# A change to a kernel

A Trainium2 kernel in raw Bass. Each change is traced through the code before it is run; then its result is given, and at the end why.

## The inputs

The reference program's inputs, by name, type and shape:

~~~text
L0_attn_query: float32 [1, 1024, 256]
L0_attn_kv_k: float32 [32, 128, 256]
L0_attn_kv_v: float32 [32, 128, 256]
L0_attn_Wq: float32 [256, 256]
L0_attn_Wo: float32 [256, 256]
L0_ffn_router_w: float32 [8, 256]
L0_ffn_w1: float32 [8, 256, 64]
L0_ffn_w2: float32 [8, 64, 256]
L0_ffn_w3: float32 [8, 256, 64]
L0_c: float32 [1, 256]
L0_wmod: float32 [256, 1536]
L1_attn_key: float32 [2, 256, 256]
L1_attn_value: float32 [2, 256, 256]
L1_attn_Wqkv: float32 [768, 256]
L1_attn_Wproj: float32 [256, 256]
L1_attn_bproj: float32 [256]
L1_ffn_ln1_w: float32 [256]
L1_ffn_ln2_w: float32 [256]
L1_ffn_wq: float32 [256, 2048]
L1_ffn_wk: float32 [256, 2048]
L1_ffn_wv: float32 [256, 2048]
L1_ffn_wo: float32 [2048, 256]
L1_ffn_gate_w: float32 [16, 256]
L1_ffn_eg_w: float32 [16, 176, 256]
L1_ffn_eu_w: float32 [16, 176, 256]
L1_ffn_ed_w: float32 [16, 256, 176]
L1_ffn_sg_w: float32 [352, 256]
L1_ffn_su_w: float32 [352, 256]
L1_ffn_sd_w: float32 [256, 352]
L1_c: float32 [1, 256]
L1_wmod: float32 [256, 1536]
~~~

## The kernel

This version passes the check below. Parts that the changes do not touch are left out, as marked.

~~~python
from contextlib import ExitStack
import numpy as np
import concourse.bass as bass
from concourse import mybir
F32 = mybir.dt.float32
BF16 = mybir.dt.bfloat16
F32R = mybir.dt.float32r
ALU = mybir.AluOpType
ACT = mybir.ActivationFunctionType
AX = mybir.AxisListType
P = 128
T = 1024
TT = T // P
# ... lines 14 to 16 left out
HD = 16
# ... lines 18 to 49 left out
class Merge:
# ... lines 51 to 54 left out
    def __init__(self, room, psum, ident, o_dram, den_dram, o_stored, o_full, o_out, s1_free, chunks, o, w_dram, gate, x, bias_dram=None):
        self.psum, self.ident, self.o_dram, self.den_dram, self.w_dram = psum, ident, o_dram, den_dram, w_dram
# ... lines 57 to 129 left out
    def add_den(self, pool, n):
        rows = self.den_rows(n)
        pool.wait_ge(self.den_loaded[n], 16 * (1 + n))
        for g in (1, 2, 3):
# ... lines 134 to 136 left out
            pool.tensor_tensor(self.den[rows, n, :], first, self.den4[rows, n, g, :], ALU.add).then_inc(self.den_steps[n], 1)
        pool.wait_ge(self.den_steps[n], 3)
    def add_sums(self, pool, n, strips):
        rows, c = self.rows(n), self.PARTS[n][2]
        pool.wait_ge(self.sums_loaded[n], 64 * (1 + n))
        for g in strips:
# ... lines 143 to 145 left out
            pool.tensor_tensor(self.o[rows, c, :], first, self.o4[rows, c, g, :], ALU.add).then_inc(self.sum_steps[n], 1)
# ... lines 147 to 165 left out
    def add_bias(self, pool, i):
        pool.tensor_tensor(self.x[:, 4 * i:4 * i + 4, :], self.x[:, 4 * i:4 * i + 4, :],
                           self.bias[:, :].unsqueeze(1).broadcast_to([P, 4, D]), ALU.add).then_inc(self.bias_done, 1)
        pool.wait_ge(self.bias_done, i + 1)
    def select(self, dve):
        by_strip = self.ident[:, :].rearrange("p (g r) -> p r g", r=32)
        for n in range(2):
            dve.tensor_reduce(self.w_direct[:, n, D:D + 1], by_strip[:, HD:HD + 1, :], AX.X, ALU.add).then_inc(self.sel_ready, 1)
# ... lines 174 to 181 left out
    def add_out(self, dve, k):
        bank = k % 4
# ... lines 184 to 186 left out
        if self.is_pair(k):
            i = k - self.PAIRS
            dve.wait_ge(self.out_free, 8 + 2 * i + 2 if i < 2 else 2 * i + 2)
            dve.tensor_tensor(self.x[:, 2 * i:2 * i + 2, :], self.x[:, 2 * i:2 * i + 2, :],
                              self.psum[:, bank, :].rearrange("p (a n) -> p a n", n=D), ALU.add).then_inc(self.out_free, 1)
# ... lines 192 to 197 left out
        dve.scalar_tensor_tensor(self.x[:, t, :], self.psum[:, bank, 0:D], self.rec_token[:, k:k + 1], self.x[:, t, :],
                                 ALU.mult, ALU.add).then_inc(self.out_free, 1)
# ... lines 200 to 206 left out
        bank = k % 4
# ... lines 208 to 229 left out
class Attention:
    def __init__(self, nc, ctx, psum, ident, ident_bf, tag, nkt, nb, o_dram, k_dram=None, v_dram=None, v_sb=None):
        self.nc, self.psum, self.ident, self.ident_bf, self.nkt, self.nb = nc, psum, ident, ident_bf, nkt, nb
        self.k_dram, self.v_dram, self.v_sb, self.o_dram = k_dram, v_dram, v_sb, o_dram
        self.per_strip = nkt * P // 2
        self.steps = nkt // 2
# ... lines 236 to 258 left out
        self.one = sb("one", [P, 1], F32)
# ... lines 260 to 275 left out
        self.table_loaded = sem("table_loaded")
# ... lines 277 to 329 left out
    def split_first_keys(self, pool):
        for piece in range(self.nch):
            cols = slice(piece * 512, (piece + 1) * 512)
            pool.wait_ge(self.k_first[piece], 32)
            pool.tensor_tensor(self.k_rows[:, 0, cols], self.k_in[:, cols], self.zeros[:, 0:1].broadcast_to([P, 512]),
                               ALU.add).then_inc(self.k_high, 1)
# ... lines 336 to 341 left out
    def high_keys(self, pool, h):
        pool.wait_ge(self.k_loaded, 96 * h)
        pool.tensor_tensor(self.k_rows[:, h % self.nb, :], self.k_in[:, :], self.zeros[:, 0:1].broadcast_to([P, self.per_strip]),
                           ALU.add).then_inc(self.k_high, 1)
# ... lines 346 to 356 left out
    def copy_v(self, pool, h):
# ... lines 358 to 366 left out
        pool.tensor_tensor(self.v_ext[:, b, :, 0:HD], v, z, ALU.add).then_inc(self.v_ready, 1)
# ... lines 368 to 383 left out
    def make_pick(self, dve):
        dve.wait_ge(self.pick_set, 1)
        one = self.ident[0:HD, 0:HD].unsqueeze(1)
        high = self.pick[:, 0, :].rearrange("p (g r) -> p g r", r=32)[:, :, 0:HD]
        low = self.pick[:, 1, :].rearrange("p (g r) -> p g r", r=STRIP)[:, :, HD:2 * HD]
        dve.tensor_copy(high, one.broadcast_to([HD, 4, HD])).then_inc(self.pick_ready, 1)
        dve.tensor_copy(low, one.broadcast_to([HD, 2, HD])).then_inc(self.pick_ready, 1)
# ... lines 391 to 397 left out
    def run(self, block, load_q, load_kr, q_loads, merge, projection, stats, front=None, weights=None, low_weights=None):
        psum, nkt, nb, steps, groups, group, us = self.psum, self.nkt, self.nb, self.steps, self.groups, self.group, self.us
# ... lines 400 to 481 left out
        def _(pool):
            def split_max(u):
# ... lines 484 to 494 left out
                pool.tensor_tensor(bf[:, :, :, MROW], neg, zero, ALU.add).then_inc(self.max_steps, 1)
# ... lines 496 to 498 left out
                pool.tensor_tensor(bf[:, :, :, MROW + 1], rest, zero, ALU.add).then_inc(self.max_steps, 1)
# ... lines 500 to 518 left out
            done = self.early
            for u in range(us):
# ... lines 521 to 546 left out
                for h in range(done, heads_split(u)):
# ... lines 548 to 550 left out
                done = heads_split(u)
# ... lines 552 to 554 left out
        def _(pe):
# ... lines 556 to 587 left out
            def turn_maxima(u):
# ... lines 589 to 595 left out
                for t in range(4):
                    parts = self.max_bf[:, u % 2, t, :, :].rearrange("p s r -> p (s r)")
                    mm = pe.matmul(psum[0:QMAX_ROWS, bank, t * P:(t + 1) * P], parts[:, 0:QMAX_ROWS], self.ident_bf[:, :], start=False, stop=(t == 3))
# ... lines 599 to 638 left out
            def slot_long(u, g):
# ... lines 640 to 647 left out
                else:
                    keep_busy(pe, psum, self.ident_bf, 8)
# ... lines 650 to 656 left out
                else:
                    keep_busy(pe, psum, self.ident_bf, 8)
                for k in steps_here[1:]:
                    merge.product(pe, k)
            def slot_short(u, g):
# ... lines 662 to 677 left out
                else:
                    keep_busy(pe, psum, self.ident_bf, 16)
# ... lines 680 to 692 left out
            else:
# ... lines 694 to 697 left out
                keep_busy(pe, psum, self.ident_bf, 14, 3)
# ... lines 699 to 701 left out
            for n in range(ahead):
                t = n + values_ahead
                first_wait(n)
                if n >= 2:
                    filling = front.filling(n) if front is not None else 0 if t < projection.tiles else 6
                    keep_busy(pe, psum, self.ident_bf, filling, 2 * (n % 2))
# ... lines 708 to 734 left out
            keep_busy(pe, psum, self.ident_bf, 45, 6)
        @block.vector
        def _(dve):
            def first_pass_chunk(n):
                u, c = n // steps, n % steps
                if self.nch == 1:
# ... lines 741 to 743 left out
                    dve.tensor_reduce(self.neg_max[:, u % 2, c:c + 1], psum[:, 2 * (n % 2):2 * (n % 2) + 2, :], AX.XY, ALU.max,
# ... lines 745 to 748 left out
                dve.tensor_reduce(self.max_part[:, u % 2, qt, ch:ch + 1],
                                  psum[:, 2 * (n % 2):2 * (n % 2) + 2, :], AX.XY, ALU.max).then_inc(self.s1_free, 1)
                if c == steps - 1:
# ... lines 752 to 754 left out
                    dve.tensor_reduce(self.neg_max[:, u % 2, :], self.max_part[:, u % 2, :, :], AX.X, ALU.max,
# ... lines 756 to 791 left out
        def _(act):
# ... lines 793 to 801 left out
            def load_table():
                act.wait_ge(self.zeros_ready, 1)
                act.activation(self.one[:, :], self.zeros[:, 0:1], ACT.Exp).then_inc(self.table_loaded, 1)
# ... lines 805 to 828 left out
            act.wait_ge(self.table_loaded, 1)
            put_row(0)
            for u in range(us):
                for j in range(nkt):
# ... lines 833 to 840 left out
                    act.activation(self.probs[:, p % self.pring, :], psum[:, self.bank_of(self.filling(j)), :],
                                   ACT.Exp).then_inc(self.exp_done, 1)
            if self.long:
                take_sums(us - 1)
            act.activation(self.one[:, :], self.zeros[:, 0:1], ACT.Sqrt).then_inc(self.table_loaded, 1)
            act.wait_ge(self.table_loaded, 2)
# ... lines 847 to 885 left out
class Front:
    COL_BANK = 6
    ROWS = ((6, 0, 2, 5), (7, 0, 5, 5), (8, 0, 3, 7), (9, 0, 4, 7), (11, 1, 0, 6), (12, 1, 1, 6), (13, 1, 2, 4), (14, 1, 5, 4), (16, 1, 3, 7), (17, 1, 4, 7))
    def __init__(self, room, psum, space, ident, ident_bf, mod_col, mod_row, gates, x, h_t, wq):
        self.psum, self.ident, self.ident_bf, self.mod_col, self.mod_row, self.gates = psum, ident, ident_bf, mod_col, mod_row, gates
# ... lines 891 to 912 left out
        self.exp_ready, self.silu_steps, self.ones_ready, self.wide_ready = (sem(n) for n in ("exp_ready", "silu_steps", "ones_ready", "wide_ready"))
        self.root_table, self.id_cast = sem("root_table"), sem("id_cast")
        self.cols_full, self.cols_taken, self.later_full, self.later_taken = (sem(n) for n in ("cols_full", "cols_taken", "later_full", "later_taken"))
        self.steps, self.var_ready, self.std_ready, self.rstd_ready = (sem(n) for n in ("steps", "var_ready", "std_ready", "rstd_ready"))
# ... lines 917 to 920 left out
    def register(self, block, attention, c_dram, wmod_dram, ident_dram, x_dram, extra_dram, extra, wq_dram):
# ... lines 922 to 945 left out
        def _(pe):
            pe.wait_ge(self.ones_ready, 1)
            keep_busy(pe, self.psum, self.ones_bf, 120)
# ... lines 949 to 965 left out
            keep_busy(pe, self.psum, self.ones_bf, 10)
            pe.wait_ge(self.wq_loaded, 16)
        @block.vector
        def _(dve):
            done = [0]
            def step(ins, n=1):
                done[0] += n
                ins.then_inc(self.steps, 1)
                dve.wait_ge(self.steps, done[0])
            dve.memset(self.ones_bf[:, :], 1.0).then_inc(self.ones_ready, 1)
            dve.memset(self.ones[:, :], 1.0).then_inc(self.ones_ready, 1)
            dve.wait_ge(self.exp_ready, 1)
            dve.tensor_scalar(self.c_exp[:, :], self.c_exp[:, :], 1.0, None, ALU.add).then_inc(self.silu_steps, 1)
# ... lines 979 to 988 left out
            step(ins, TT)
            for t in range(TT - 1):
                dve.bn_aggr(self.mv[:, t, :], self.stats[:, t, :]).then_inc(self.steps, 1)
            step(dve.bn_aggr(self.mv[:, TT - 1, :], self.stats[:, TT - 1, :]), TT)
            dve.tensor_scalar(self.var[:, :], self.mv[:, :, 1], LN_EPS, None, ALU.add).then_inc(self.var_ready, 1)
            dve.wait_ge(self.std_ready, 1)
            step(dve.reciprocal(self.rstd[:, :], self.var[:, :]))
# ... lines 996 to 1003 left out
            dve.tensor_scalar(self.mod_col[:, 2:4], self.psum[:, self.COL_BANK, 2:4], 1.0, None, ALU.add).then_inc(self.cols_taken, 1)
            dve.wait_ge(self.cols_taken, 2)
            for i in range(2):
                dve.wait_ge(self.turned_x, 4 * i + 4)
                dve.tensor_scalar(self.h_t[:, 1, i * 512:(i + 1) * 512], self.psum[:, 2 + i, :], self.mod_col[:, 3:4], self.mod_col[:, 1:2],
                                  ALU.mult, ALU.add).then_inc(self.h_dve, 1)
        @block.scalar
        def _(act):
            act.wait_ge(self.c_loaded, 16)
            act.activation(self.c_exp[:, :], self.c[:, :], ACT.Exp, scale=-1.0).then_inc(self.exp_ready, 1)
            act.wait_ge(self.exp_ready, 1)
# ... lines 1015 to 1022 left out
            act.activation(self.ident_bf[:, :], self.ident[:, :], ACT.Copy).then_inc(self.id_cast, 1)
# ... lines 1024 to 1046 left out
        _, layer, v, bank = self.ROWS[at]
# ... lines 1048 to 1083 left out
    def take_columns(self, dve):
        dve.wait_ge(self.diagonals, 1)
        dve.tensor_reduce(self.mod_col[:, 4:12], self.mod_flat[:, :, :].rearrange("p a (c n) -> p (a c) n", n=P), AX.X,
                          ALU.add).then_inc(self.columns, 1)
        dve.wait_ge(self.columns, 1)
    def make_gates(self, pool, spare):
# ... lines 1090 to 1094 left out
        pool.tensor_scalar(spare[:, :], spare[:, :], -1.0, None, ALU.add).then_inc(self.gate_steps, 1)
# ... lines 1096 to 1107 left out
def keep_busy(pe, psum, ident_bf, n, bank=7):
    for _ in range(n):
        pe.matmul(psum[:, bank, 0:P], ident_bf[:, :], ident_bf[:, :], start=True, stop=True)
class Normal:
# ... lines 1112 to 1119 left out
        self.steps, self.var_ready, self.std_ready, self.rstd_ready, self.shift_ready = (
            r.sem(n) for n in ("steps", "var_ready", "std_ready", "rstd_ready", "shift_ready"))
# ... lines 1122 to 1127 left out
    def register(self, block, psum, x, stats, ident, ident_bf, scale_col, bias_col, h_t, loads=(), behind=20):
        mv, var, std, rstd, shift, xn = self.mv, self.var, self.std, self.rstd, self.shift, self.xn
        steps, var_ready, std_ready, rstd_ready, shift_ready = self.steps, self.var_ready, self.std_ready, self.rstd_ready, self.shift_ready
# ... lines 1131 to 1136 left out
        def _(dve):
# ... lines 1138 to 1140 left out
            dve.tensor_scalar(var[:, :], mv[:, :, 1], LN_EPS, None, ALU.add).then_inc(var_ready, 1)
# ... lines 1142 to 1147 left out
            for half in range(2):
                dve.wait_ge(turned, 4 * half + 4)
                dve.tensor_scalar(h_t[:, 1, half * 512:(half + 1) * 512], psum[:, 2 + half, :], scale_col[:, 1:2], bias_col[:, 1:2],
                                  ALU.mult, ALU.add).then_inc(h_dve, 1)
            dve.wait_ge(h_dve, 2)
        @block.tensor
        def _(pe):
            keep_busy(pe, psum, ident_bf, 32)
# ... lines 1156 to 1163 left out
            keep_busy(pe, psum, ident_bf, behind)
# ... lines 1165 to 1178 left out
    def __init__(self, room, psum, h_t, w, names, highs, lows, v_sb=None, whole=None):
        self.whole = whole
        self.psum, self.h_t, self.w, self.names, self.highs, self.lows, self.v_sb = psum, h_t, w, names, highs, lows, v_sb
# ... lines 1182 to 1201 left out
        mm = pe.matmul(self.psum[:, 4 + n % 4, :], self.w[:, k, i, c * P:(c + 1) * P], self.h_t[:, k, half * 512:(half + 1) * 512],
                       start=(k == 0), stop=(k == DC - 1))
# ... lines 1204 to 1244 left out
                act.activation(self.highs[i][:, c, half * 512:(half + 1) * 512], self.psum[:, 4 + n % 4, :], ACT.Copy,
                               scale=0.25 if i == 0 else 1.0).then_inc(self.high_done, 1)
    def values(self, act):
        for t in range(self.tiles):
            act.wait_ge(self.v_full, t + 1)
            act.activation(self.v_sb[:, :, t, :], self.psum[:, 4 + t % 4, 0:D].rearrange("p (h d) -> p h d", d=HD),
                           ACT.Copy).then_inc(self.v_taken, 1)
    def low_parts(self, dve, chunks):
        for n, (i, c, half) in enumerate(self.pieces):
            if c not in chunks:
                continue
            cut = slice(half * 512, (half + 1) * 512)
            dve.wait_ge(self.high_done, n + 1)
            dve.scalar_tensor_tensor(self.lows[i][:, c, cut], self.psum[:, 4 + n % 4, :], 0.25 if i == 0 else 1.0, self.highs[i][:, c, cut],
                                     ALU.mult, ALU.subtract).then_inc(self.low_done, 1)
def rank_experts(dve, scores, n_exp, s, above, rank, best, e, steps, done, less_ready):
    def step(ins):
        done[0] += 1
        ins.then_inc(steps, 1)
        dve.wait_ge(steps, done[0])
    step(dve.tensor_copy(s[:, :, :].rearrange("p t e -> p (t e)"), scores))
    step(dve.tensor_reduce(best[:, :], s[:, :, :], AX.X, ALU.max))
    dve.tensor_tensor(e[:, :, :], s[:, :, :], best[:, :].unsqueeze(2).broadcast_to([P, TT, n_exp]),
                      ALU.subtract).then_inc(less_ready, 1)
    for e_at in range(n_exp):
        for lo, hi, op in ((0, e_at, ALU.is_ge), (e_at, n_exp, ALU.is_gt)):
            if lo < hi:
# ... lines 1272 to 1284 stand in the diff
    step(dve.tensor_reduce(total[:, :], e[:, :, :], AX.X, ALU.add))
    step(dve.reciprocal(total[:, :], total[:, :]))
    dve.tensor_tensor(e[:, :, :], e[:, :, :], total[:, :].unsqueeze(2).broadcast_to([P, TT, n_exp]),
                      ALU.mult).then_inc(cw_ready, 1)
def experts_low(nc, psum, h_t, h_bf, scale_col, bias_col, weights, ident, ident_bf, gate, x, stats):
    ff, hid, n_exp, top = 64, 512, 8, 2
    mt = hid // P
    with ExitStack() as ctx:
        normal = Normal(Room(nc, ctx, "n1", CLEARED))
        r = Room(nc, ctx, "low", CLEARED)
        s = r.sb("s", [P, TT, n_exp])
        above = r.sb("above", [P, TT, n_exp, n_exp])
        rank = r.sb("rank", [P, TT, n_exp])
        best = r.sb("best", [P, TT])
        e = r.sb("e", [P, TT, n_exp])
        total = r.sb("total", [P, TT])
        one = r.sb("one", [P, 2])
        w_router, w_bf, w2 = weights.router, weights.up, weights.down
        x1 = r.sb("x1", [P, 2, hid], BF16)
        x3 = r.sb("x3", [P, 2, hid], BF16)
        act1 = r.sb("act1", [P, 2, hid], BF16)
        hid_bf = r.sb("hid_bf", [P, 2, hid], BF16)
        hid_w = r.sb("hid_w", [P, 2, hid])
        hid_parts = r.sb("hid_parts", [P, 2, 2, mt, P], F32R)
        add = r.sb("add", [P, 2, 2 * D])
        s_full, steps, less_ready, exp_ready, cw_ready, one_set, table_loaded = (
            r.sem(n) for n in ("s_full", "steps", "less_ready", "exp_ready", "cw_ready", "one_set", "table_loaded"))
        full, x1_done, x3_done, silu_done = (r.sem(n) for n in ("full", "x1_done", "x3_done", "silu_done"))
# ... lines 1313 to 1315 left out
        normal.register(block, psum, x, stats, ident, ident_bf, scale_col, bias_col, h_t, behind=0)
# ... lines 1317 to 1323 left out
        def _(pe):
# ... lines 1325 to 1351 left out
            for t in range(TT):
                if t % 4 == 0:
                    normal.half_ready(pe, t // 4)
                for k in range(DC):
                    mm = pe.matmul(psum[:, 0, t * n_exp:(t + 1) * n_exp], h_t[:, k, t * P:(t + 1) * P], w_router[:, k, :],
                                   start=(k == 0), stop=(k == DC - 1))
            mm.then_inc(s_full, 1)
            up(0)
            up(1)
            keep_busy(pe, psum, ident_bf, 50)
# ... lines 1362 to 1369 left out
        def _(act):
# ... lines 1371 to 1386 left out
            act.activation(one[:, 1:2], one[:, 0:1], ACT.Exp).then_inc(table_loaded, 1)
            act.wait_ge(less_ready, 1)
            act.activation(e[:, :, :], e[:, :, :], ACT.Exp).then_inc(exp_ready, 1)
# ... lines 1390 to 1398 left out
            act.activation(one[:, 1:2], one[:, 0:1], ACT.Sqrt).then_inc(table_loaded, 1)
            act.wait_ge(table_loaded, 2)
        @block.vector
        def _(dve):
            def weigh(t):
                dve.wait_ge(silu_done, t + 1)
                dve.wait_ge(x3_done, t + 1)
                dve.tensor_tensor(hid_bf[:, t % 2, :], act1[:, t % 2, :], x3[:, t % 2, :], ALU.mult).then_inc(hid_done, 1)
                dve.wait_ge(hid_done, t + 1)
                if t >= 2:
                    dve.wait_ge(turned, t - 1)
                dve.tensor_tensor(hid_w[:, t % 2, :].rearrange("p (e f) -> p e f", f=ff), hid_bf[:, t % 2, :].rearrange("p (e f) -> p e f", f=ff),
                                  e[:, t, :].unsqueeze(2).broadcast_to([P, n_exp, ff]), ALU.mult).then_inc(hw_done, 1)
            def low(t):
                dve.wait_ge(hid_hi, t + 1)
                dve.tensor_tensor(hid_parts[:, t % 2, 1, :, :].rearrange("p m n -> p (m n)"), psum[:, turned_bank(t), :],
                                  hid_parts[:, t % 2, 0, :, :].rearrange("p m n -> p (m n)"), ALU.subtract).then_inc(hid_lo, 1)
            def add_pair(i):
                dve.wait_ge(y_full, 2 * i + 2)
                if i >= 2:
                    dve.wait_ge(x_done, i - 1)
                dve.tensor_tensor(add[:, i % 2, :].rearrange("p (a n) -> p a n", n=D),
                                  psum[:, y_bank(i), :].rearrange("p (a n) -> p a n", n=D),
                                  gate.unsqueeze(1).broadcast_to([P, 2, D]), ALU.mult).then_inc(add_done, 1)
                dve.wait_ge(add_done, i + 1)
                dve.tensor_tensor(x[:, 2 * i:2 * i + 2, :], x[:, 2 * i:2 * i + 2, :],
                                  add[:, i % 2, :].rearrange("p (a n) -> p a n", n=D), ALU.add).then_inc(x_done, 1)
            def statistics(i):
                dve.wait_ge(x_done, i + 1)
                for t in (2 * i, 2 * i + 1):
                    dve.bn_stats(stats[:, t, :], x[:, t, :]).then_inc(stats_done, 1)
            dve.memset(one[:, 0:1], 0.0).then_inc(one_set, 1)
            for i in range(2):
                normal.half_ready(dve, i)
                dve.tensor_copy(h_bf[:, :, i * 512:(i + 1) * 512], h_t[:, :, i * 512:(i + 1) * 512]).then_inc(cast, 1)
# ... lines 1434 to 1440 stand in the diff
                if t > 0:
                    low(t - 1)
                if t >= 3 and t % 2 == 1:
                    add_pair((t - 3) // 2)
            low(TT - 1)
            for i in range(TT // 2 - 1):
                statistics(i)
            add_pair(TT // 2 - 1)
            statistics(TT // 2 - 1)
            dve.wait_ge(stats_done, TT)
            dve.wait_ge(cast, 2)
FH, FD = 16, 128
EXPERTS, TOP, HIDDEN = 16, 6, 176
SHARED = 2 * HIDDEN
UNITS = EXPERTS * HIDDEN + SHARED
UT = -(-UNITS // P)
PARTS = [(0, 0), (0, 1), (1, 0)]
FF_SCALE = 1.0 / float(np.sqrt(np.float32(FD)))
class WideWeights:
    def __init__(self, nc, ctx, qk_dram, wv_dram, wo_dram):
        def sb(name, shape, dt=F32):
            return ctx.enter_context(nc.sbuf_tensor(f"wide_{name}", shape, dt))
        self.qk_dram, self.wv_dram, self.wo_dram = qk_dram, wv_dram, wo_dram
        self.wn = wn = 2 * DC * FD
        self.qk_in, self.wv_in, self.wo_in = sb("qk_in", [P, wn]), sb("wv_in", [P, wn]), sb("wo_in", [P, D])
        self.wqk = sb("wqk", [P, 2, 2, wn], F32R)
        self.wv = sb("wv", [P, 1, 2, wn], F32R)
        self.wo = sb("wo", [P, 2, 2, D], F32R)
# ... lines 1469 to 1480 left out
    def split_first(self, pool, n):
# ... lines 1482 to 1489 left out
        pool.tensor_tensor(parts[:, par, 0, :], src[:, :], self.zero[:, :].broadcast_to([P, size]), ALU.add).then_inc(self.high, 1)
# ... lines 1491 to 1493 left out
def wide_attention(nc, psum, x, stats, scale_row, bias_row, scale_col, weights, mask_dram, ident, ident_bf, x2, rstd2, loads):
# ... lines 1495 to 1501 left out
    slots = TT
# ... lines 1503 to 1505 left out
    with ExitStack() as ctx:
# ... lines 1507 to 1521 left out
        one = r.sb("one", [P, 1])
# ... lines 1523 to 1527 left out
        steps, var_ready, std_ready, centred, y_ready, squared, rstd_ready = (
            r.sem(n) for n in ("steps", "var_ready", "std_ready", "centred", "y_ready", "squared", "rstd_ready"))
        even_ready, odd_ready, turned_t, table_loaded = (r.sem(n) for n in ("even_ready", "odd_ready", "turned_t", "table_loaded"))
# ... lines 1531 to 1542 left out
        def walk(eng, slot):
            many = 4 * slots
            for p in range(head_slots):
                slot(0, p, many)
            with eng.Fori(0, iters - 1) as it:
                for p in range(head_slots, 2 * slots + head_slots):
                    slot(it, p, many)
            for p in range(head_slots, 2 * slots + 7):
                slot(iters - 1, p, 2 * slots)
        def tile_of(p, n):
            return (p // slots, p % slots) if 0 <= p < n else None
        def piece_in(p, n):
            piece = plan.get(p % (2 * slots))
            if piece is None:
                return None
            r, h = p // (2 * slots), 2 * (p // (2 * slots)) + piece[1]
            return (ahead + r * pieces + order[piece], piece[0], h, piece[2]) if h * slots < n else None
# ... lines 1560 to 1565 left out
        turned_head = slots + slots // 2
# ... lines 1567 to 1570 left out
        def bank7(p, n):
            h, i, whole = p // slots, p % slots, 0 <= p < n
# ... lines 1573 to 1594 left out
        def _(pool):
            def split(it, n, each, parts, par, src, size, loaded, hi, lo, used):
                pool.wait_ge(loaded, it * (16 * each) + 16 * (n + 1 - each))
                pool.wait_ge(*used)
                pool.tensor_tensor(parts[:, par, 0, :], src[:, :], zero[:, :].broadcast_to([P, size]), ALU.add).then_inc(hi, 1)
# ... lines 1600 to 1607 left out
            def split_wo(it, h):
                split(it, h, 2, wo, h % 2, wo_in, D, wo_loaded, wo_hi, wo_lo,
                      (wo_full, it * slots + 4 * (h - 1)))
# ... lines 1611 to 1619 left out
        def _(pe):
# ... lines 1621 to 1642 left out
            def scores(it, h, i):
                par, n = h % 2, (i + 1) * P
                if 8 * h + i >= 2:
                    pe.wait_ge(exp_done, it * (2 * slots) + (slots * h + i - 1))
# ... lines 1647 to 1653 left out
            def turn(it, h, i):
                pe.wait_ge(exp_done, it * (2 * slots) + (slots * h + i + 1))
                for part in range(turned_banks(i)):
                    if h > 0 or i > 4 * part:
                        pe.wait_ge(pt_lo, it * (2 * turned_head) + (turned_to(h, i - 1, part) if i > 4 * part else turned_to(h - 1, slots - 1, part)))
# ... lines 1659 to 1662 left out
            def times_v(it, h, half):
                par = h % 2
                if h > 0 or half > 0:
                    pe.wait_ge(wo_taken, it * (2 * slots) + (slots * h + 4 * half))
                pe.wait_ge(pt_lo, it * (2 * turned_head) + turned_to(h, 4 * half + 3, half))
                pe.wait_ge(proj_lo, it * pieces + pieces_to("v", h, 1 + 2 * half))
                n = 4 * (half + 1)
                for j in range(n):
                    lo = max(0, (j - 4 * half) * P)
                    mm = product(psum[:, 7, lo:512], lambda a: v[:, a, j, par, :], lambda b: p_t[half][:, b, j, lo:512], j == 0, j == n - 1)
                mm.then_inc(av_full, 1)
            def times_wo(it, h, pair):
                par = h % 2
                if pair % 2 == 0:
                    pe.wait_ge(ao_lo, it * 4 + (2 * h + pair // 2 + 1))
                else:
                    pe.wait_ge(wo_taken, it * (2 * slots) + (slots * h + 2 * pair))
                if pair == 0:
                    pe.wait_ge(wo_lo, it * 2 + (h + 1))
                for n in range(2):
                    at = (2 * (pair % 2) + n) * P
                    mm = product(psum[:, 7, n * D:(n + 1) * D], lambda a: ao[:, a, at:at + P], lambda b: wo[:, par, b, :], True, True)
                mm.then_inc(wo_full, 1)
            def slot(it, p, n):
                tile, piece, past, use = tile_of(p, n), piece_in(p, n), tile_of(p - 2, n), bank7(p, n)
                if tile:
                    scores(it, *tile)
                if use and use[1] == "av":
                    times_v(it, use[0], use[2])
                if piece:
                    project(it, *piece)
# ... lines 1694 to 1699 stand in the diff
                if t % 2 == 0:
                    pe.wait_ge(even_ready, t // 2 + 1)
                else:
                    pe.wait_ge(odd_ready, t // 2 + 1)
                for c in range(DC):
                    mm = pe.transpose(psum[:, 2 * c + t // 4, (t % 4) * P:(t % 4 + 1) * P], xn[:, t, c * P:(c + 1) * P], ident[:, :])
                mm.then_inc(turned_t, 1)
            keep_busy(pe, psum, ident_bf, 25)
            pe.wait_ge(t_lo, DC)
            for n, what in enumerate("qk"):
                project(0, n, what, 0, 0, 6 + n)
            pe.wait_ge(t_lo, 2 * DC)
            walk(pe, slot)
            keep_busy(pe, psum, ident_bf, 15, 4)
        def piece_of(what, h, at, part):
            if what == "v":
                return v[:, part, 2 * at:2 * at + 2, :, :].rearrange("p t h n -> p (t h n)")
            return (q_t if what == "q" else k_t)[:, h % 2, part, at * 512:(at + 1) * 512]
        def turned_of(i, bank, part):
            return p_t[i // 4][:, part, 4 * bank:min(4 * bank + 4, i + 1), (i % 4) * P:(i % 4 + 1) * P]
        def turned_from(i, bank):
            n = min(4, i + 1 - 4 * bank)
            return psum[:, 4 + bank, 0:n * P].rearrange("p (j n) -> p j n", n=P)
        @block.scalar
        def _(act):
            def take_projection(it, count, what, h, at, bank=6):
                act.wait_ge(proj_full, it * pieces + (count + 1))
                act.activation(piece_of(what, h, at, 0), psum[:, bank, :], ACT.Copy,
# ... lines 1728 to 1732 left out
            def slot(it, p, n):
                tile, piece, past, use = tile_of(p - 1, n), piece_in(p - 1, n), tile_of(p - 3, n), bank7(p - 1, n)
# ... lines 1735 to 1738 left out
                if use and use[1] == "av":
                    act.wait_ge(av_full, it * 4 + (2 * use[0] + use[2] + 1))
                    act.activation(ao[:, 0, :], psum[:, 7, :], ACT.Copy).then_inc(ao_hi, 1)
                if tile:
                    h, i = tile
                    act.wait_ge(max_ready, it * (2 * slots) + (slots * h + i + 1))
                    act.activation(probs[:, i % 2, 0:(i + 1) * P], bank_pair(i)[:, 0:(i + 1) * P], ACT.Exp,
# ... lines 1746 to 1775 left out
            act.activation(one[:, :], zero[:, :], ACT.Exp).then_inc(table_loaded, 1)
            act.wait_ge(table_loaded, 1)
# ... lines 1778 to 1780 left out
            walk(act, slot)
            act.activation(one[:, :], zero[:, :], ACT.Sqrt).then_inc(last_table, 1)
            act.wait_ge(last_table, 1)
            for t in range(TT):
                act.wait_ge(wo_taken, (FH - 1) * slots + t + 1)
# ... lines 1786 to 1791 left out
        def _(dve):
# ... lines 1793 to 1796 left out
            def add_wo(it, h, pair):
                par = h % 2
                dve.wait_ge(wo_full, it * slots + (4 * h + pair + 1))
                if pair % 2 == 0:
                    dve.wait_ge(rec_done, it * 4 + (2 * h + pair // 2 + 1))
                for n in range(2):
                    t = 2 * pair + n
                    dve.scalar_tensor_tensor(x2[:, t, :], psum[:, 7, n * D:(n + 1) * D], rec[:, par, t:t + 1],
                                             x2[:, t, :], ALU.mult, ALU.add).then_inc(wo_taken, 1)
            def invert(it, h, half):
                dve.wait_ge(exp_done, it * (2 * slots) + (slots * h + 4 * (half + 1)))
# ... lines 1808 to 1813 left out
            def slot(it, p, n):
                tile, piece, past, use = tile_of(p - 1, n), piece_in(p - 1, n), tile_of(p - 3, n), bank7(p - 1, n)
                if tile:
                    h, i = tile
                    dve.wait_ge(sc_full, it * (2 * slots) + (slots * h + i + 1))
                    last = bank_pair(i)[:, i * P:(i + 1) * P]
                    dve.tensor_tensor(last, last, mask[:, :], ALU.add).then_inc(masked, 1)
                    dve.wait_ge(masked, it * (2 * slots) + (slots * h + i + 1))
                    dve.tensor_reduce(neg_max[:, i:i + 1], bank_pair(i)[:, 0:(i + 1) * P], AX.X, ALU.max,
# ... lines 1823 to 1827 left out
                if use and use[1] == "av":
                    dve.wait_ge(ao_hi, it * 4 + (2 * use[0] + use[2] + 1))
                    dve.tensor_tensor(ao[:, 1, :], psum[:, 7, :], ao[:, 0, :], ALU.subtract).then_inc(ao_lo, 1)
                    invert(it, use[0], use[2])
                elif use:
                    add_wo(it, use[0], use[2])
            def centre(t):
                dve.scalar_tensor_tensor(x2[:, t, :], x[:, t, :], mv[:, t, 0:1], scale_row, ALU.subtract, ALU.mult).then_inc(centred, 1)
            def variance(half):
                cut = slice(4 * half, 4 * half + 4)
                dve.wait_ge(squared, 4 * half + 4)
                dve.tensor_scalar(var[:, 1, cut], squares[:, cut], 1.0 / D, RMS_EPS, ALU.mult, ALU.add).then_inc(var_ready, 1)
# ... lines 1840 to 1851 left out
            dve.tensor_scalar(var[:, 0, :], mv[:, :, 1], LN_EPS, None, ALU.add).then_inc(var_ready, 1)
# ... lines 1853 to 1856 left out
            for t in range(TT):
# ... lines 1858 to 1860 left out
                dve.scalar_tensor_tensor(x2[:, t, :], x2[:, t, :], rstd[:, 0, t:t + 1], bias_row, ALU.mult, ALU.add).then_inc(y_ready, 1)
# ... lines 1862 to 1878 left out
            walk(dve, slot)
            dve.wait_ge(last_squared, TT)
            dve.tensor_scalar(var[:, 1, :], squares[:, :], 1.0 / D, RMS_EPS, ALU.mult, ALU.add).then_inc(last_var, 1)
# ... lines 1882 to 1884 left out
def experts_high(nc, psum, x2, rstd, scale_col, h_t, w_router, gu_in, dn_in, gu_dram, down_dram, cw_dram, ident, ident_bf, gate, x, out_dram):
    n_exp, top = EXPERTS, TOP
# ... lines 1887 to 1896 left out
    with ExitStack() as ctx:
# ... lines 1898 to 1903 left out
        s = r.sb("s", [P, TT, n_exp])
        above = r.sb("above", [P, TT, n_exp, n_exp])
        rank = r.sb("rank", [P, TT, n_exp])
        best = r.sb("best", [P, TT])
        e = r.sb("e", [P, TT, n_exp])
        total = r.sb("total", [P, TT])
        one = r.sb("one", [P, 2])
# ... lines 1911 to 1925 left out
        s_full, steps, less_ready, exp_ready = (r.sem(n) for n in ("s_full", "steps", "less_ready", "exp_ready"))
        cw_ready, cw_turned, cw_steps, cw_stored = (r.sem(n) for n in ("cw_ready", "cw_turned", "cw_steps", "cw_stored"))
        one_set, table_loaded = r.sem("one_set"), r.sem("table_loaded")
        block = r.block()
        def walk(eng, position, between):
            for k in range(head_pos):
                position(0, k)
                if k in between:
                    between[k]()
            with eng.Fori(0, iters) as it:
                for k in range(head_pos, head_pos + 4):
                    position(it, k)
            for k in range(head_pos + 4 * iters, n_pos):
                position(0, k)
# ... lines 1940 to 1970 left out
        def _(pe):
# ... lines 1972 to 1984 left out
            def position(it, k):
                tile, half = place(k)
                par = tile % 2
                if half == 0:
                    pe.wait_ge(gu_lo, it * 2 + (tile + 1))
                if k < 2:
                    pe.wait_ge(t_lo, DC * (half + 1))
                if k == 1:
                    pe.wait_ge(steps, 1)
                if 2 <= k < 2 + free:
                    pe.wait_ge(hid_done, k - 1)
                elif k >= 2 + free:
                    pe.wait_ge(silu_done, it * 4 + (k - 1))
                    pe.wait_ge(prod_done, it * 4 + (k - 1 - free))
                for i in range(2):
                    for c in range(DC):
                        for n, (a, b) in enumerate(PARTS):
                            at = (i * DC + c) * P
                            mm = pe.matmul(psum[:, 2 * (k % 2) + i, :], gu[:, par, a, at:at + P],
                                           t_parts[:, b, c, half * 512:(half + 1) * 512],
                                           start=(c == 0 and n == 0), stop=(c == DC - 1 and n == len(PARTS) - 1))
                mm.then_inc(gu_full, 1)
                if k == n_pos - 1:
                    down(it, k - 1)
                elif k >= lag:
                    down(it, k - lag)
                if k == n_pos - 2:
                    down(it, k - 1)
            def turn_weights():
                pe.wait_ge(cw_ready, 1)
# ... lines 2015 to 2021 stand in the diff
                else:
                    pe.wait_ge(odd_ready, t // 2 + 1)
                for c in range(DC):
                    mm = pe.transpose(psum[:, 4 + 2 * c + t // 4, (t % 4) * P:(t % 4 + 1) * P], xn[:, t, c * P:(c + 1) * P], ident[:, :])
                mm.then_inc(turned_t, 1)
            keep_busy(pe, psum, ident_bf, 12, 0)
            for half in range(2):
                pe.wait_ge(h_act, half + 1)
                pe.wait_ge(h_dve, half + 1)
                for t in range(4 * half, 4 * half + 4):
# ... lines 2032 to 2038 stand in the diff
                for t in range(4 * half, 4 * half + 4):
                    for c in range(DC):
                        mm = pe.transpose(psum[:, t // 2, (t % 2) * D + c * P:(t % 2) * D + (c + 1) * P],
                                          y_t[:, c, t * P:(t + 1) * P], ident[:, :])
                    mm.then_inc(y_turned, 1)
            turn_results(0)
            down(0, n_pos - 1)
            turn_results(1)
        @block.scalar
        def _(act):
            def split_gu(it, n):
                if n >= 1:
                    act.wait_ge(w_loaded[n % 2], it * 32 + 32 * ((n + 1) // 2))
                if n >= 2:
                    act.wait_ge(gu_full, it * 4 + (2 * n - 2))
                act.activation(gu[:, n % 2, 0, :], gu_in[:, n % 2, :], ACT.Copy).then_inc(gu_hi, 1)
            def split_dn(it, n):
                if n >= 2:
                    act.wait_ge(down_done, it * 4 + (2 * n - 2))
                act.activation(dn[:, n % 2, 0, :], dn_in[:, n % 2, :], ACT.Copy).then_inc(dn_hi, 1)
            def take_results(half):
                act.wait_ge(down_done, n_pos - 2 + 2 * half)
                for c in range(DC):
                    act.activation(y_t[:, c, half * 512:(half + 1) * 512], psum[:, 4 + 2 * c + half, :], ACT.Copy).then_inc(y_taken, 1)
            def position(it, k):
                act.wait_ge(gu_full, it * 4 + (k + 1))
                act.activation(silu[:, k % 2, :], psum[:, 2 * (k % 2), :], ACT.Silu).then_inc(silu_done, 1)
                if k % 2 == 0 and k < turned_at:
                    split_gu(it, k // 2 + 1)
                if k == turned_at - 1:
                    split_gu(it, UT - 1)
                act.wait_ge(hid_done, it * 4 + (k + 1))
                if k >= 4:
                    act.wait_ge(down_done, it * 4 + (k - 3))
                act.activation(hid_parts[:, k % 4, 0, :], hid[:, k % 2, :], ACT.Copy).then_inc(hid_hi, 1)
                if k % 2 == 1 and k < n_pos - 2:
                    split_dn(it, k // 2 + 1)
                if k == n_pos - 2:
                    take_results(0)
            def silu_table(n):
                act.activation(one[:, 1:2], one[:, 0:1], ACT.Silu).then_inc(table_loaded, 1)
                act.wait_ge(table_loaded, n)
            def exponentials():
                act.wait_ge(less_ready, 1)
                act.activation(e[:, :, :], e[:, :, :], ACT.Exp).then_inc(exp_ready, 1)
                silu_table(2)
            for t in range(1, TT, 2):
                act.activation(xn[:, t, :], x2[:, t, :], ACT.Copy, scale=rstd[:, t:t + 1]).then_inc(odd_ready, 1)
            split_gu(0, 0)
            for half in range(2):
                act.wait_ge(turned_t, 4 * half + 4)
                act.activation(h_t[:, 0, half * 512:(half + 1) * 512], psum[:, 4 + half, :], ACT.Copy, scale=scale_col[:, 0:1]).then_inc(h_act, 1)
            for half in range(2):
                act.wait_ge(h_dve, half + 1)
                for c in range(DC):
                    act.activation(t_parts[:, 0, c, half * 512:(half + 1) * 512], psum[:, 4 + 2 * c + half, :], ACT.Copy,
# ... lines 2095 to 2102 stand in the diff
            def split(it, n):
                par = n % 2
                pool.wait_ge(gu_hi, it * 2 + (n + 1))
                pool.tensor_tensor(gu[:, par, 1, :], gu_in[:, par, :], gu[:, par, 0, :], ALU.subtract).then_inc(gu_lo, 1)
                pool.wait_ge(dn_hi, it * 2 + (n + 1))
                pool.tensor_tensor(dn[:, par, 1, :], dn_in[:, par, :], dn[:, par, 0, :], ALU.subtract).then_inc(dn_lo, 1)
            pool.memset(cw_t[:, :], 1.0).then_inc(cw_steps, 1)
            pool.memset(one[:, 0:1], 0.0).then_inc(one_set, 1)
            def residual(i):
                tiles = slice(2 * i, 2 * i + 2)
                pool.tensor_tensor(x2[:, tiles, :], x2[:, tiles, :], gate.unsqueeze(1).broadcast_to([P, 2, D]), ALU.mult).then_inc(x2_gated, 1)
                pool.wait_ge(x2_gated, i + 1)
                pool.tensor_tensor(x[:, tiles, :], x[:, tiles, :], x2[:, tiles, :], ALU.add).then_inc(x2_added, 1)
            for n in range(3):
                split(0, n)
            pool.wait_ge(even_ready, TT // 2)
            pool.wait_ge(odd_ready, TT // 2)
            for i in range(TT // 2):
                split(0, 3 + i)
                residual(i)
            with pool.Fori(1 + TT // 4, (UT - 1) // 2) as it:
                split(it, 1)
                split(it, 2)
        @block.vector
        def _(dve):
            def position(it, k):
                tile, half = place(k)
                par = tile % 2
                dve.wait_ge(silu_done, it * 4 + (k + 1))
                if k < free:
                    dve.tensor_tensor(hid[:, k % 2, :], silu[:, k % 2, :], psum[:, 2 * (k % 2) + 1, :], ALU.mult).then_inc(hid_done, 1)
                else:
                    dve.tensor_tensor(prod[:, k % 2, :], silu[:, k % 2, :], psum[:, 2 * (k % 2) + 1, :], ALU.mult).then_inc(prod_done, 1)
                    if half == 0:
                        dve.wait_ge(cw_loaded[par], it * 32 + 32 * (tile // 2))
                    dve.wait_ge(prod_done, it * 4 + (k + 1 - free))
                    dve.tensor_tensor(hid[:, k % 2, :], prod[:, k % 2, :], cw[:, par, half * 512:(half + 1) * 512], ALU.mult).then_inc(hid_done, 1)
                dve.wait_ge(hid_hi, it * 4 + (k + 1))
# ... lines 2141 to 2147 stand in the diff
                for half in range(2):
                    dve.tensor_copy(cw_t[0:n_exp, half * 512:(half + 1) * 512], psum[0:n_exp, 5 + 2 * half, :]).then_inc(cw_steps, 1)
            for t in range(0, TT, 2):
                dve.tensor_scalar(xn[:, t, :], x2[:, t, :], rstd[:, t:t + 1], None, ALU.mult).then_inc(even_ready, 1)
            for half in range(2):
                dve.wait_ge(turned_t, 4 * half + 4)
                dve.tensor_scalar(h_t[:, 1, half * 512:(half + 1) * 512], psum[:, 6 + half, :], scale_col[:, 1:2], None, ALU.mult).then_inc(h_dve, 1)
            for half in range(2):
                for c in range(DC):
                    dve.wait_ge(t_hi, DC * half + c + 1)
                    cut = slice(half * 512, (half + 1) * 512)
                    dve.scalar_tensor_tensor(t_parts[:, 1, c, cut], psum[:, 4 + 2 * c + half, :], scale_col[:, c:c + 1], t_parts[:, 0, c, cut],
                                             ALU.mult, ALU.subtract).then_inc(t_lo, 1)
            dve.wait_ge(s_full, 1)
            rank_experts(dve, psum[:, 3, 0:TT * n_exp], n_exp, s, above, rank, best, e, steps, done, less_ready)
            walk(dve, position, {0: weights, 1: take_weights})
            dve.wait_ge(x2_added, TT // 2)
            for i in range(TT // 2):
                g = gated[:, i % 2, :].rearrange("p (a n) -> p a n", n=D)
                dve.wait_ge(y_turned, 2 * i + 2)
                dve.tensor_tensor(g, psum[:, i, :].rearrange("p (a n) -> p a n", n=D),
                                  gate.unsqueeze(1).broadcast_to([P, 2, D]), ALU.mult).then_inc(gated_done, 1)
                dve.wait_ge(gated_done, i + 1)
                dve.tensor_tensor(x[:, 2 * i:2 * i + 2, :], x[:, 2 * i:2 * i + 2, :], g, ALU.add).then_inc(x_done, 1)
def adaln_two_layers(nc, i, out):
    CLEARED.clear()
    with ExitStack() as ctx:
# ... lines 2175 to 2178 left out
        psum = ctx.enter_context(nc.psum_tensor("psum", [P, 8, 512], F32))
# ... lines 2180 to 2182 left out
        ident_bf = sb("ident_bf", [P, P], BF16)
# ... lines 2184 to 2198 left out
        with ExitStack() as part:
            with ExitStack() as core:
                low_weights.semaphores(nc, core)
                attention = Attention(nc, core, psum, ident, ident_bf, "a0", nk0 // P, 3, o0, i["k0"], i["v0"])
# ... lines 2203 to 2209 left out
                front = Front(attention.room, psum, merge.o4, ident, ident_bf, mod_col, mod_row, gates, x, h_t, wq[:, :, 0, :])
# ... lines 2211 to 2214 left out
        with ExitStack() as part:
            h_bf = part.enter_context(nc.sbuf_tensor("h_bf", [P, DC, T], BF16))
            experts_low(nc, psum, h_t, h_bf, mod_col[:, 6:8], mod_col[:, 4:6], low_weights, ident, ident_bf, gates[:, 1, :], x, stats)
        low_part.close()
        with ExitStack() as part:
            weights = WideWeights(nc, part, i["wqk2"], i["wv2"], i["wo2"])
            with ExitStack() as core:
                weights.semaphores(nc, core)
                v_sb = core.enter_context(nc.sbuf_tensor("v_sb", [P, H, TT, HD], F32))
                attention = Attention(nc, core, psum, ident, ident_bf, "a1", T // P, 4, o1, v_sb=v_sb)
# ... lines 2225 to 2231 left out
                with ExitStack() as front:
                    wqkv = front.enter_context(nc.sbuf_tensor("wqkv", [P, DC, 3, D], F32))
                    with ExitStack() as before:
                        normal = Normal(Room(nc, before, "n2", CLEARED),
                                        merge.o4[:, 0, 0:2, :].rearrange("p g t -> p (g t)").rearrange("p (t n) -> p t n", n=D))
                        normal.register(normal.room.block(), psum, x, stats, ident, ident_bf, mod_col[:, 10:12], mod_col[:, 8:10], h_t,
# ... lines 2238 to 2247 left out
            wide_attention(nc, psum, x, stats, mod_row[:, 5, :], mod_row[:, 4, :], ln_w[:, 0:2], weights, i["mask"], ident, ident_bf, x2, rstd2[:, :],
                           [(w_router[:, :, :], chunks(i["router1"])), (gu_in[:, 0, :], i["w_gu"][0]), (dn_in[:, 0, :], i["w_dn"][0])])
            experts_high(nc, psum, x2, rstd2, ln_w[:, 2:4], h_t, w_router, gu_in, dn_in, i["w_gu"], i["w_dn"], cw1, ident, ident_bf,
# ... lines 2251 to 2297 left out
~~~

## The check

Each version is built for the chip and then run in the instruction-level simulator with its race detector on. The run must end, and the outputs must be finite and agree with the reference within bounds. A version can fail by a data race, a semaphore race, a deadlock, NaN or inf, wrong values, a read of memory that it has not written, or a refusal by the build. The simulator fills memory that was never written with NaN and refuses most reads of bytes that still belong to an earlier tile.

## Change 1, to the kernel above

~~~diff
--- before.py
+++ after.py
@@ -1272,13 +1272,13 @@
                 dve.tensor_tensor(above[:, :, e_at, lo:hi], s[:, :, lo:hi], s[:, :, e_at:e_at + 1].broadcast_to([P, TT, hi - lo]),
                                   op).then_inc(steps, 1)
                 done[0] += 1
-    dve.wait_ge(steps, done[0])
-    step(dve.tensor_reduce(rank[:, :, :], above[:, :, :, :], AX.X, ALU.add))
-def best_softmax(dve, n_exp, top, rank, e, total, steps, done, exp_ready, cw_ready):
+def best_softmax(dve, n_exp, top, above, rank, e, total, steps, done, exp_ready, cw_ready):
     def step(ins):
         done[0] += 1
         ins.then_inc(steps, 1)
         dve.wait_ge(steps, done[0])
+    dve.wait_ge(steps, done[0])
+    step(dve.tensor_reduce(rank[:, :, :], above[:, :, :, :], AX.X, ALU.add))
     step(dve.tensor_scalar(rank[:, :, :], rank[:, :, :], float(top), None, ALU.is_lt))
     dve.wait_ge(exp_ready, 1)
     step(dve.tensor_tensor(e[:, :, :], e[:, :, :], rank[:, :, :], ALU.mult))
@@ -1434,7 +1434,7 @@
             dve.wait_ge(s_full, 1)
             done = [0]
             rank_experts(dve, psum[:, 0, 0:TT * n_exp], n_exp, s, above, rank, best, e, steps, done, less_ready)
-            best_softmax(dve, n_exp, top, rank, e, total, steps, done, exp_ready, cw_ready)
+            best_softmax(dve, n_exp, top, above, rank, e, total, steps, done, exp_ready, cw_ready)
             dve.wait_ge(cw_ready, 1)
             for t in range(TT):
                 weigh(t)
@@ -1694,6 +1694,8 @@
                 if past:
                     turn(it, *past)
                 if use and use[1] == "wo":
+                    if p >= 2 * slots:
+                        keep_busy(pe, psum, ident_bf, (4, 4, 22, 16)[use[2]], 5)
                     times_wo(it, use[0], use[2])
             keep_busy(pe, psum, ident_bf, 105)
             for t in range(TT):
@@ -2015,7 +2017,7 @@
                 for t in range(TT):
                     mm = pe.transpose(psum[0:n_exp, 5 + 2 * (t // 4), (t % 4) * P:(t % 4 + 1) * P], e[:, t, :], ident[:, :])
                 mm.then_inc(cw_turned, 1)
-            keep_busy(pe, psum, ident_bf, 45, 0)
+            keep_busy(pe, psum, ident_bf, 18, 0)
             for t in range(TT):
                 if t % 2 == 0:
                     pe.wait_ge(even_ready, t // 2 + 1)
@@ -2032,7 +2034,9 @@
                     for k in range(DC):
                         mm = pe.matmul(psum[:, 3, t * n_exp:(t + 1) * n_exp], h_t[:, k, t * P:(t + 1) * P], w_router[:, k, :],
                                        start=(k == 0), stop=(k == DC - 1))
-            mm.then_inc(s_full, 1)
+                    if t == TT - 1:
+                        mm.then_inc(s_full, 1)
+                    keep_busy(pe, psum, ident_bf, 2, 0)
             walk(pe, position, {2: turn_weights})
             def turn_results(half):
                 pe.wait_ge(y_taken, DC * (half + 1))
@@ -2095,8 +2099,10 @@
                                    scale=scale_col[:, c:c + 1]).then_inc(t_hi, 1)
             split_dn(0, 0)
             act.wait_ge(one_set, 1)
-            silu_table(1)
-            walk(act, position, {0: exponentials})
+            act.activation(one[:, 1:2], one[:, 0:1], ACT.Exp).then_inc(table_loaded, 1)
+            act.wait_ge(table_loaded, 1)
+            exponentials()
+            walk(act, position, {})
             take_results(1)
         @block.gpsimd
         def _(pool):
@@ -2141,7 +2147,7 @@
                 dve.tensor_tensor(hid_parts[:, k % 4, 1, :], hid[:, k % 2, :], hid_parts[:, k % 4, 0, :], ALU.subtract).then_inc(hid_lo, 1)
             done = [0]
             def weights():
-                best_softmax(dve, n_exp, top, rank, e, total, steps, done, exp_ready, cw_ready)
+                best_softmax(dve, n_exp, top, above, rank, e, total, steps, done, exp_ready, cw_ready)
             def take_weights():
                 dve.wait_ge(cw_turned, 1)
                 dve.wait_ge(cw_steps, 1)
~~~

### Trace

1. The hunks, in order.
- H1: `dve.wait_ge(steps, done[0])` and the reduce `above` → `rank` move from the end of `rank_experts` to the start of `best_softmax`, which gains the argument `above`. Touches `steps`, `done`, `rank`, `above`.
- H2: `experts_low` passes `above`.
- H3: in `wide_attention`, TensorE `slot`: for `p >= 2 * slots` and a "wo" use, `keep_busy` writes `psum[:, 5, 0:P]` 4, 4, 22 or 16 times before `times_wo`.
- H4: `experts_high`, the first `keep_busy` on bank 0 goes from 45 to 18 matmuls.
- H5: the router loop increments `s_full` at `t == TT - 1`, and two filler matmuls into bank 0 follow every tile.
- H6: ScalarE replaces `silu_table(1)` with an Exp on `one` plus `wait_ge(table_loaded, 1)`, and calls `exponentials()` before `walk`.
- H7: `weights()` passes `above`.

2. H1, H2. In `experts_low` the two calls are adjacent, so the VectorE stream is unchanged. `done` is one list shared by both functions, so the counts carry over.

3. H1, H7 in `experts_high`. The wait and the reduce now run in `weights()`, after `position(0, 0)`. Does anything write `above` in between? VectorE `position` writes `hid`, `prod` and `hid_parts` only. With 16 experts there are 2 steps, then 15 `is_ge` and 16 `is_gt` comparisons, so `done` = 33. `wait_ge(steps, 33)` precedes the reduce. TensorE's `pe.wait_ge(steps, 1)` at k == 1 still marks the copy out of bank 3. The reorder holds.

4. H6, cycle test. ScalarE now blocks on `less_ready` before position 0.
- `less_ready` needs `s_full` and VectorE's earlier `t_lo` work.
- That work needs `t_hi`, which ScalarE issues before this point.
- `s_full` needs `h_act` and `h_dve`, also earlier.
- TensorE position 0 needs `gu_lo >= 1`, which GpSimd's `split(0, 0)` raises behind `gu_hi` from `split_gu(0, 0)`, issued before.

No cycle forms. `table_loaded` counts 1 for the Exp, waited on, and 2 for `silu_table(2)`, as before. `one[:, 0:1]` is read after `act.wait_ge(one_set, 1)`, and the two writes of `one[:, 1:2]` are separated by the wait. `e` is read after `less_ready`.

5. H4, H5. The increment sits on the last matmul of t = 7, the same instruction as before. The Trainium skill, "TensorE: Matmul & The Clock Gate", states that matmuls start and end in program order, so it covers all of bank 3. The fillers use `start=True` on bank 0 and leave bank 3's bits alone. During this stretch ScalarE and VectorE read banks 4 to 7 and bank 3. The first reader of bank 0 is the Silu after `gu_full >= 1`, which follows the fillers on TensorE. Position 0 opens bank 0 with `start=True` and covers all 512 columns. These hunks are clean.

6. H3, who else uses bank 5. `turned_from(i, bank)` reads `psum[:, 4 + bank, 0:n * P]` with `n = min(4, i + 1 - 4 * bank)`. Bank 5 therefore holds the turned blocks 4 to i of tiles i = 4..7, and columns 0:128 are block 4. `turn` writes them, and they are copied into `p_t` as a high and a low part through `turned_of`, with `pt_lo` marking the end. The lines of those copies are left out. The filler overwrites exactly columns 0:128 with the identity product.

7. Timing of the slots. TensorE slot p runs `scores(p)`, then `turn` of `tile_of(p - 2)`, then the new filler, then `times_wo`. ScalarE and VectorE handle `past = tile_of(p - 3)` in their slot p, so the tile turned in TensorE slot p is taken in their slot p + 1. The filler follows `turn` directly, with no wait between them. The waits of `times_wo` come after the filler. If the tile turned in that slot has i ≥ 4, the filler destroys block 4 before or while it is read.

8. Which slots carry a "wo" use? The body of `bank7` is left out, so the printed waits bound it.
- `times_v(h, half)` waits for `pt_lo` of tile `4*half + 3`. Tile 3 is turned at p = 8h+5 and tile 7 at p = 8h+9. `times_v` precedes `turn` within a slot, so half 0 falls at p ≥ 8h+6 and half 1 at p ≥ 8h+10.
- `times_v(h, half)` waits `wo_taken >= 8h + 4*half`. The order on bank 7 is av(h,0), wo0, wo1, av(h,1), wo2, wo3, which is six uses in eight slots, one per slot.
- The last walk ends at p = 2·8+6 = 22 for h = 1, so wo3 falls at p ≤ 8h+14.
- `turn(h+1, 0, part 0)` at p = 8h+10 writes bank 4, and its copy goes to `p_t[0]`. av(h,0) must have read `p_t[0]` by then, which puts it at 8h+6..8h+10.

9. Tiles turned by slot, for p = 8h+x: x = 6..9 turns tiles 4..7, x = 10..13 turns tiles 0..3 of the next head, and x = 14 turns tile 4.
- Earliest placement: av0 at 6, wo0 at 7, wo1 at 8 or 9, av1 at 10, wo2 and wo3 at 11 to 13. Here wo0 and wo1 share a slot with a turn into bank 5.
- Late placement: av0 at 9, wo0 at 10, wo1 at 11, av1 at 12, wo2 at 13, wo3 at 14. Here wo3 shares a slot with tile 4.
- A clean placement needs all four wo uses and av1 inside x = 10..13, which is five uses in four slots. That is impossible.

At least one wo slot per head follows a turn into bank 5, unless `p >= 16` excludes it or `past` is None.

10. Does the guard `p >= 2 * slots` exclude those slots? The loop body covers p from `head_slots` to `15 + head_slots`.
- For h = 0, p ≥ 16 means x ≥ 16, so no use of head 0 qualifies.
- For h = 1, it means x ≥ 8, so p = 16..22 qualify.
- In the tail walk n = 16, so `past` exists only for p ≤ 17, and p = 18..22 are plainly idle slots that the filler suits.
- The guard does not test n. Inside `Fori`, n = 32, and slots p ≥ 16 get the filler while tiles are still turned.
- `head_slots` is left out. If it is 7, the body reaches p = 22, where tile 4 of the next head is turned. If it is smaller, p = 16 and 17 (tiles 6 and 7 of h = 1) still qualify, in the tail as well.

11. The slots at x = 10..13 are also exposed. The last reader of bank 5 is the copy of tile 7, turned at x = 9. At x = 10, `turn(h+1, 0, 0)` waits only for `turned_to(h, 7, part 0)`, not part 1. A filler at p = 18 is thus unordered with that read. From av(h,1) onward the wait on `turned_to(h, 7, 1)` closes this gap. The counts 22 and 16 for pairs 2 and 3 lie after av1 and may be safe in the tail. Pairs 0 and 1 precede av1: they are safe only at p < 16, meaning x = 7 for one of them. wo0 falls at x ≥ 7, so wo1 falls at x ≥ 8, which is p ≥ 16 for h = 1.

12. Test wo1 of h = 1. At x = 8 or 9 it follows a turn of tile 6 or 7 with no wait. At x = 10 or 11 it precedes av1. There `turn` waits cover part 0 only: at x = 11, `turn(2, 1, 0)` waits `turned_to(2, 0, 0)`, a later count that would order it in the loop. That placement forces wo3 to x = 14, and in the tail there is no such turn at all. Every placement leaves a filler write to `psum[:, 5, 0:128]` unordered with a reader. The Trainium skill, "PSUM — Partial Sum Buffer", states that a TensorE write and another engine's read on one bank and quadrant collide.

13. Weighing. The `experts_low` and `experts_high` hunks close. H3 writes bank 5 while a turned block there is waiting to be read. The exact slot rests on the unprinted `bank7`, but the printed waits leave no safe placement. The `exp_done` wait in `turn` orders ScalarE's Exp, not VectorE's low-part read. Wrong probabilities would show only at the end of the run, so the race detector should stop it first, on bank 5 in `wide_attention`.

Verdict before the run: it fails with a data race (chance of passing: 17 in 100).

### Result

The version failed with a data race.

~~~text
PsumBankConflict: PSUM bank conflict (core 0): Activation READ(psum) and the earlier PE WRITE(psum) both use PSUM bank 5, partitions 0-31, and nothing orders them: the earlier instruction is PE instruction #6449 and engine Activation is only synchronized with PE instructions through #6445.
Prior Instruction I-16678 :  PE Matmult out=[dt.float32@psum_set+2560:[[4096, 128], [1, 128]]] in=[dt.bfloat16@ident_bf_set:[[128, 128], [1, 128]], dt.bfloat16@ident_bf_set:[[128, 128], [1, 128]]] start_tensor_calc=True stop_tensor_calc=True tile_size=(128, 128) tile_position=(0, 0) 
Current Instruction I-17580 : ACT Activation wait:S[wide_turned]>=R[Activation_tmp_17577] out=[dt.float32r@wide_p_t1_set+2304:[[8192, 128], [512, 3], [1, 128]]] in=[dt.float32@psum_set+2560:[[4096, 128], [1, 384]], 0, 1, 0] func=ActivationFunctionType.Copy  update:S[wide_pt_hi]++1
~~~

## Trying a fix

Steps 6, 7 and 10 found this fault. PE #6449 is a filler writing `psum[:, 5, 0:P]`; PSUM offset 2560 is bank 5. The Activation copy reads 384 columns, tile 6, synchronized only through #6445, so the four fillers behind the turn, likely #6446 to #6449, are unordered. A repair needs an idle bank and a guard true only in the tail.

~~~diff
--- before.py
+++ after.py
@@ -1695,6 +1695,6 @@
                     turn(it, *past)
                 if use and use[1] == "wo":
-                    if p >= 2 * slots:
-                        keep_busy(pe, psum, ident_bf, (4, 4, 22, 16)[use[2]], 5)
+                    if p >= n:
+                        keep_busy(pe, psum, ident_bf, (4, 4, 22, 16)[use[2]], 0)
                     times_wo(it, use[0], use[2])
             keep_busy(pe, psum, ident_bf, 105)
~~~

Head and loop pass n = 32, so `p >= n` leaves fillers only in the tail, where n = 16 and no scores remain. Bank 0 likely belongs to even tiles; its last reader is then the Exp of tile 6, and `turn` at p = 16 waits `exp_done` for that tile before the filler. All four counts stay. The risk is the left-out `bank_pair`: if bank 0 served tile 7, a filler at p = 16 would race. No wait is added, so no new deadlock arises. Chance of passing: 88 in 100.

The patched version passed the check.

The run confirms that fillers on bank 0 behind `p >= n` pass; it was not run on a chip. The patch cures the fault and gives up the loop body's fillers. "A repair needs an idle bank" is too strong: in the tail, bank 5 behind a wait on `pt_lo` for tile 7's part 1 would also do for fillers placed after the turn of tile 7 at p = 17. At p = 16 that wait would come before the turn it depends on and deadlock, so a filler there cannot use it. Choosing bank 0 guessed at the left-out `bank_pair`. The hunks in `experts_high` were not tested alone.

## Why change 1 failed

The rule comes from the message and the Trainium skill, "PSUM — Partial Sum Buffer": two engines on one bank and quadrant need a semaphore between them. Before the change `turn` was the writer of bank 5 in these slots, and its `pt_lo` waits protected the copies. A chip would be harmed (not run): block 4 is overwritten, or the accesses collide.

The trace in hindsight. Step 7 decided it, with step 10 on the guard; step 12 named wo1 at x = 8, after tile 6.

Step 6 rested on the left-out copies, and steps 8 to 12 on the left-out `bank7` and `head_slots`. The message makes it likely that a pair 0 or 1 use shares the slot that turns tile 6, and shows that ScalarE's high copy is the reader met first, where step 13 pointed at VectorE's low part. The bound 8h+14 of step 8 is loose: VectorE's lag of one slot gives 8h+13, which rules out the late placement of step 9. Step 10 is wrong to call p = 18 plainly idle: as step 11 shows, the copy of tile 7 may still be reading bank 5 there, and a wait on its part 1 would order a filler behind it. The second exposure, named at p = 18 in step 11, cannot arise in the patched version, whose fillers in `slot` leave bank 5 alone.

To carry over. When filler matmuls are added inside a slot function, list for every walk and every p that the guard admits what the scratch bank holds and which semaphore orders its readers against the filler. A guard meant for the tail has to tell the tail from the loop body, here by testing `n` as well as `p`, where the loop body reaches the same p while tiles are still turned. The tail too turns tiles 6 and 7, at p = 16 and 17, so either the copies of the last turn before the filler are waited for, or the filler goes to a bank whose last reader an earlier wait already covers.
